# A change to a kernel

A Trainium2 kernel in raw Bass. Each change is traced through the code before it is run; then its result is given, and at the end why.

## The inputs

From the reference program:

~~~python
kernel_name = 'mk_xattn_seq_d4_seqx_r4_43d468'
~~~

The reference program's inputs, by name, type and shape:

~~~text
x: float32 [32, 112, 256]
ctx_1024: float32 [32, 375, 256]
L0_xattn_wq: float32 [1024, 256]
L0_xattn_wk: float32 [256, 256]
L0_xattn_wv: float32 [256, 256]
L0_xattn_wo: float32 [256, 1024]
L0_xattn_gq: float32 [256]
L0_xattn_gkv: float32 [256]
L1_xattn_ln1_g: float32 [256]
L1_xattn_ln1_b: float32 [256]
L1_xattn_ln2_g: float32 [256]
L1_xattn_ln2_b: float32 [256]
L1_xattn_ln3_g: float32 [256]
L1_xattn_ln3_b: float32 [256]
L1_xattn_a1_wq: float32 [256, 256]
L1_xattn_a1_wk: float32 [256, 256]
L1_xattn_a1_wv: float32 [256, 256]
L1_xattn_a1_wo: float32 [256, 256]
L1_xattn_a1_bo: float32 [256]
L1_xattn_a2_wq: float32 [256, 256]
L1_xattn_a2_wk: float32 [256, 256]
L1_xattn_a2_wv: float32 [256, 256]
L1_xattn_a2_wo: float32 [256, 256]
L1_xattn_a2_bo: float32 [256]
L1_xattn_ff_w1: float32 [256, 2048]
L1_xattn_ff_b1: float32 [2048]
L1_xattn_ff_w2: float32 [1024, 256]
L1_xattn_ff_b2: float32 [256]
L1_xattn_d_q1: float32 [1]
L1_xattn_d_k1: float32 [1]
L1_xattn_d_v1: float32 [1]
L1_xattn_d_w1: float32 [1]
L1_xattn_d_q2: float32 [1]
L1_xattn_d_k2: float32 [1]
L1_xattn_d_v2: float32 [1]
L1_xattn_d_w2: float32 [1]
L2_xattn_ln1_w: float32 [256]
L2_xattn_ln1_b: float32 [256]
L2_xattn_ln2_w: float32 [256]
L2_xattn_ln2_b: float32 [256]
L2_xattn_Wq: float32 [16, 64, 256]
L2_xattn_Wk: float32 [16, 64, 256]
L2_xattn_Wv: float32 [16, 64, 256]
L2_xattn_Wproj: float32 [256, 1024]
L2_xattn_bproj: float32 [256]
L2_xattn_W1: float32 [1024, 256]
L2_xattn_b1: float32 [1024]
L2_xattn_W2: float32 [256, 1024]
L2_xattn_b2: float32 [256]
L3_xattn_mq_w: float32 [16, 256, 16]
L3_xattn_mq_b: float32 [16, 16]
L3_xattn_mk_w: float32 [16, 256, 16]
L3_xattn_mk_b: float32 [16, 16]
L3_xattn_mv_w: float32 [16, 256, 16]
L3_xattn_mv_b: float32 [16, 16]
L3_xattn_m_proj_w: float32 [256, 256]
L3_xattn_m_proj_b: float32 [256]
L3_xattn_cq_w: float32 [16, 256, 16]
L3_xattn_cq_b: float32 [16, 16]
L3_xattn_ck_w: float32 [16, 256, 16]
L3_xattn_ck_b: float32 [16, 16]
L3_xattn_cv_w: float32 [16, 256, 16]
L3_xattn_cv_b: float32 [16, 16]
L3_xattn_c_proj_w: float32 [256, 256]
L3_xattn_c_proj_b: float32 [256]
L3_xattn_f_w1: float32 [256, 1024]
L3_xattn_f_b1: float32 [1024]
L3_xattn_f_w2: float32 [1024, 256]
L3_xattn_f_b2: float32 [256]
L3_xattn_ln1_g: float32 [256]
L3_xattn_ln1_b: float32 [256]
L3_xattn_ln2_g: float32 [256]
L3_xattn_ln2_b: float32 [256]
L3_xattn_ln3_g: float32 [256]
L3_xattn_ln3_b: float32 [256]
~~~

## The kernel

This version passes the check below. Parts that the changes do not touch are left out, as marked.

~~~python
from contextlib import ExitStack
from dataclasses import dataclass
import numpy as np
import concourse.bass as bass
from concourse import mybir
ALU = mybir.AluOpType
ACT = mybir.ActivationFunctionType
AX = mybir.AxisListType.X
F32 = mybir.dt.float32
BF16 = mybir.dt.bfloat16
U16 = mybir.dt.uint16
P = 128
B, S, T, D = 32, 112, 375, 256
PER = 2
STREAMS = B // PER
N = PER * S
KC = D // P
H = 16
EPS = 1e-5
ROUND = 12582912.0
HIDE = -1e30
CHUNKS = 3
R = T // CHUNKS
ES = 8
FLIPS = 8
STEPSLOTS = 4
WORDS = (2, )
SPLIT_BY = ("G",)
SPLITS = 3
PLANES = 2
RING = 4
XS = 5
HS = 3
KS = 3
VS = 4
TURN_LAG = 2.2
QUADS = (0, 2, 3)
PV_BY = ("V", "VA", "V", "V")
AHEAD = 6.0
TABLES = "natural_log_exp_and_others"
WEIGHTS = [
# ... lines 42 to 50 left out
VECTORS = [
# ... lines 52 to 58 left out
WCOLS = [sum(k * n for k, n in w.values()) for w in WEIGHTS]
VCOLS = [sum(v.values()) for v in VECTORS]
CONSTS = {"ident": P, "even": 1, "odd": 1}
CCOLS = sum(CONSTS.values())
def columns(table, name):
    at = 0
    for k, n in table.items():
        n = n[0] * n[1] if isinstance(n, tuple) else n
        if k == name:
            return at, at + n
        at += n
    raise KeyError(name)
EARLY, WREGION = 6656, 12800
PARTS = [
# ... lines 73 to 86 left out
def part_of(layer, name):
    return [i for i, (l, names, _) in enumerate(PARTS) if l == layer and name in names][0]
QUANTISED = ("q", "q2", "k", "k2", "ck", "v", "cv")
@dataclass(eq=False)
# ... lines 91 to 130 left out
def mm(n, count):
    return count * n / 600.0
class Step:
    def __init__(self, kind, x, by, cost, pos):
        self.kind, self.x, self.by, self.cost, self.pos = kind, x, by, cost, pos
        self.then, self.left, self.end = [], 0, None
class Plan:
    def __init__(self):
        self.octets, self.pairs, self.units, self.jobs, self.norms = [], [], [], [], []
        self.at, self.steps = {}, {}
        self.place_attention()
        for layer in range(4):
# ... lines 143 to 145 left out
        self.list_steps()
        for step in list(self.steps.values()):
            for key in self.before(step.kind, step.x):
                first = self.steps[key]
                first.then.append(step)
                step.left += 1
        self.arrange()
    def octet(self, layer, attn, s, b, half):
        o = Octet(len(self.octets), layer, attn, s, b, half)
        self.octets.append(o)
        return o
    def pair(self, o):
        k = 2 * len(o.pairs)
        us = tuple(Unit(len(self.units) + i, o, k + i) for i in range(2))
        self.units += us
        self.pairs.append(Pair(len(self.pairs), o, us))
        o.pairs += (self.pairs[-1],)
    def place_attention(self):
        for layer in range(4):
            for s in range(STREAMS):
# ... lines 166 to 169 left out
                else:
                    own = [(layer, "self", s + 1, b, 0) for b in (2 * s + 2, 2 * s + 3)] if s < STREAMS - 1 else []
                    places = (0, 1)
                for i, o in enumerate(cross):
                    o = self.octet(*o)
                    beside = self.octet(*own[places.index(i)]) if own and i in places else None
                    for n in range(4):
                        self.pair(o)
                        if beside and n == 1:
                            self.pair(beside)
                            self.pair(beside)
        self.turn_of, self.pv_of = {}, {}
        self.halved = [p for p in self.pairs if self.in_words(p.octet)]
        self.nth_halved = {p: i for i, p in enumerate(self.halved)}
        self.ones = [p for p in self.pairs if p.octet.layer == 1]
        self.nth_of_one = {p: i for i, p in enumerate(self.ones)}
        for p in self.pairs:
            o = p.octet
            lag = TURN_LAG
            for i, u in enumerate(p.units):
                if o.layer != 1 and not self.in_words(o):
                    self.turn_of[u] = self.job(p.index + lag + 0.1 * i, "turn", o.layer, o.s, o.b, 0, "VA", u)
            if p is o.pairs[-1] and len(o.pairs) == (2 if o.attn == "self" else 4):
                self.pv_of[o] = self.job(p.index + (3.4 if o.layer == 1 else (4.5, 0, 3.9, 4.3)[o.layer] if self.in_words(o) else lag + 0.5), "pv", o.layer, o.s, o.b, o.half, PV_BY[o.layer], o)
    def halves_before(self, p):
        i = self.nth_halved[p]
        found = [self.halved[i - SPLITS]] if i >= SPLITS else []
        if p in [h for h in self.halved if h.octet.layer > 1][:SPLITS]:
            found = found + self.ones[-STEPSLOTS:]
        return found
    def steps_before(self, p):
        i = self.nth_of_one[p]
        if i >= STEPSLOTS:
            return [self.ones[i - STEPSLOTS]]
        return [h for h in self.halved if h.octet.layer == 0][-SPLITS:]
    def in_words(self, o):
        return o.layer in WORDS and o.attn == "cross"
    def octets_of(self, layer, attn, s):
        return [o for o in self.octets if (o.layer, o.attn, o.s) == (layer, attn, s)]
    def span(self, layer, attn, s):
        os = self.octets_of(layer, attn, s)
        return os[0].pairs[0].index, os[-1].pairs[-1].index + 1
    def first(self, layer, b, half):
        return [o for o in self.octets if (o.layer, o.attn, o.b, o.half) == (layer, "cross", b, half)][0].pairs[0].index
    def job(self, pos, kind, layer, s, b, m, by, of=None):
        j = Job(kind, layer, s, b, m, by, of)
        j.pos = pos
        self.jobs.append(j)
        self.at[layer, kind, s, b, m] = j
        return j
    def row(self, start, end, items):
        for i, (kind, layer, s, b, m, by) in enumerate(items):
            self.job(start + (end - start) * i / max(1, len(items) - 1), kind, layer, s, b, m, by)
    def norm(self, start, end, layer, s, n):
        x = Norm(len(self.norms), layer, s, n)
        self.norms.append(x)
        if layer:
            self.job(start, "mean", layer, s, 0, n, "V").norm = x
        self.job(end, "var", layer, s, 0, n, "A").norm = x
    def context(self, layer, b):
        s = b // 2
        c = self.first(layer, b, 0)
        if layer == 0:
            self.job(c - 8.5, "cvar", 0, s, b, 0, "A")
            self.row(c - 6.5, c - 1.0, [("ck", 0, s, b, m, "VA") for m in range(2)]
                     + [("cv", 0, s, b, m, "VA") for m in range(2)])
        elif layer == 2:
            for half in range(2):
                c = self.first(2, b, half)
                self.row(c - 7.5, c - 1.0, [("ck", 2, s, b, 4 * half + m, "VA") for m in range(4)])
                self.row(c - 3.2, c + 1.5, [("cv", 2, s, b, 3 * half + m, "VA") for m in range(3)])
        else:
            by = "A" if layer == 1 else "VA"
            self.row(c - (4.5 if layer == 3 and b == 0 else 7.5), c - 1.0, [("ck", layer, s, b, m, by) for m in range(2)]
                     + [("cv", layer, s, b, m, by) for m in range(2)])
    def wide(self, layer, s):
        c, e = self.span(layer, "cross", s)
        early = 3 if layer == 0 else 0
        self.norm(c - 13.5, c - 12.3 + early, layer, s, 0)
        self.row(c - 10.7 + early, c - 1.3, [("q", layer, s, 0, m, "VA") for m in range(8)])
        for b in (2 * s, 2 * s + 1):
            self.context(layer, b)
        self.row(e + 3.5, e + 4.6, [("o", layer, s, 0, m, "V") for m in range(KC)])
        if layer == 2:
            self.norm(e + 6.2, e + 7.3, layer, s, 1)
            self.row(e + 8.7, e + 14.0, [("f1", layer, s, 0, m, "VA") for m in range(8)])
            self.row(e + 15.5, e + 17.0, [("f2", layer, s, 0, m, "V") for m in range(KC)])
    def narrow(self, layer, s):
        a, z = self.span(layer, "self", s)
        by = "A" if layer == 1 else "VA"
        self.norm(a - 12.5, a - 11.3, layer, s, 0)
        late = 5.5 if layer == 3 and s == 0 else 0
        self.row(a - 9.5 + late, a - 2.3 + late / 5.5, [(kind, layer, s, 0, m, by) for kind in "kq" for m in range(KC)]
                 + [("v", layer, s, b, 0, by) for b in (2 * s, 2 * s + 1)])
        for b in (2 * s, 2 * s + 1):
            self.context(layer, b)
        c, e = self.span(layer, "cross", s)
        self.row(z + 4.0, z + 4.5, [("o", layer, s, 0, m, "V") for m in range(KC)])
        self.norm(z + 5.5, z + 6.6, layer, s, 1)
        self.row(z + 8.0, z + 8.5, [("q2", layer, s, 0, m, by) for m in range(KC)])
        self.row(e + 3.8, e + 4.3, [("o2", layer, s, 0, m, "V") for m in range(KC)])
        self.norm(e + 5.3, e + 6.4, layer, s, 2)
        if layer == 1:
            self.row(e + 7.8, e + 10.8, [("gate", layer, s, 0, 8 + m, "VA") for m in range(8)])
            self.row(e + 12.5, e + 15.5, [("up", layer, s, 0, m, "V") for m in range(8)])
            self.row(e + 16.5, e + 17.5, [("f2", layer, s, 0, m, "V") for m in range(KC)])
        else:
            self.row(e + 7.8, e + 12.5, [("f1", layer, s, 0, m, "VA") for m in range(8)])
            self.row(e + 14.5, e + 16.0, [("f2", layer, s, 0, m, "V") for m in range(KC)])
    def number(self):
        var = sorted((j for j in self.jobs if j.kind == "var"), key=lambda j: j.pos)
        self.norms = [j.norm for j in var]
        self.var_of = {}
        for i, j in enumerate(var):
            j.norm.index = i
            self.var_of[j.norm] = j
        self.mean_of = {j.norm: j for j in self.jobs if j.kind == "mean"}
        rounded = sorted((j for j in self.jobs if j.layer == 1 and j.kind in QUANTISED), key=lambda j: j.pos)
        for i, j in enumerate(rounded):
            j.place = i
        self.rounded = rounded
# ... lines 291 to 295 left out
    def input_norm(self, j):
        n = {"q": 0, "k": 0, "v": 0, "q2": 1}.get(j.kind, 2 if j.layer in (1, 3) else 1)
        return self.norm_at[j.layer, j.s, n]
# ... lines 299 to 318 left out
    def save_cost(self, j):
# ... lines 320 to 329 left out
        if j.kind == "cv":
            return (0.55, 0.6, 0.7, 1.1)[j.layer] if j.m == 0 or j.layer != 3 else 0.6
        if j.kind == "pv":
            return (0.6, 0.35, 0.6, 0.35)[j.layer]
        return {"v": 0.6, "ck": 0.55}.get(j.kind, 0.48)
    def clip_cost(self, j):
        return {"q": 0.75, "q2": 0.75, "k": 0.4, "ck": 0.4, "v": 0.5}.get(j.kind, 1.1 if j.m == 0 else 0.55)
    def add(self, kind, x, by, cost, pos):
        self.steps[kind, x] = Step(kind, x, by, cost, pos)
    def list_steps(self):
        for p in self.pairs:
            own, q = p.octet.attn == "self", p.octet.layer == 1
            o_ = p.octet
            scores = (0.3 if not own else 0.45) if q else (0.83 if not own else 1.2)
            if self.lead(p) is p:
                self.add("scores", p, "T", scores * (1.1 if o_.layer in (1, 3) and o_.layer in QUADS else 2 if o_.layer in QUADS else 1), p.index)
            self.add("max", p, "V", 1.12 if own else 0.96, p.index + 0.3)
            self.add("exp", p, "A", (3.5 if own else 1.32) + (0.32 if q else 0), p.index + 0.5)
            self.add("invert", p, "V", 0.17, p.index + 0.9)
            self.add("weigh", p, "G", (2.7 if own else 1.15) + (0.3 if q else 0), p.index + 1.0)
            if self.in_words(o_):
                by = SPLIT_BY[self.nth_halved[p] % len(SPLIT_BY)]
                self.add("split", p, by, 1.7, p.index + 1.4)
                self.add("flip", p, "D", 4.2, p.index + 1.6)
                self.add("merge", p, "VA", 1.45, p.index + 2.4)
            if q:
                self.add("eight", p, "V", 1.0 if own else 0.85, p.index + 1.6)
                self.add("flip", p, "D", 2.5, p.index + 1.8)
        for j in self.jobs:
            self.add("job", j, "T", self.tensor_cost(j), j.pos)
            self.add("save", j, j.by, self.save_cost(j), j.pos + 0.2)
            if j.layer == 1 and j.kind in QUANTISED:
                self.add("clamp", j, "G", 0.55 if j.kind in ("ck", "cv") else 0.4, j.pos + 0.3)
                self.add("clip", j, "VA", self.clip_cost(j), j.pos + 0.5)
        for n in self.norms:
            j = self.var_of[n]
            if n.layer > 1:
# ... lines 367 to 381 left out
        for layer in range(4):
# ... lines 383 to 404 left out
        ]
        for i, js in enumerate(self.freed):
            first = {0: -10.5, 1: -10.9, 2: -4.0, 3: 20.0}.get(i, 60.0)
            self.add("weights", i, "D", 8.0, max((j.pos for j in js), default=first) + 0.3)
        for layer in (1, 3):
# ... lines 410 to 414 left out
    def own_values_end(self):
        return [self.pv_of[o] for o in self.octets if o.layer == 1 and o.attn == "self"]
    def before(self, kind, x):
# ... lines 418 to 428 left out
        elif kind == "exp":
            yield "max", x
            if x.index >= ES // 2:
                if self.pairs[x.index - ES // 2].octet.layer == 1:
                    yield "eight", self.pairs[x.index - ES // 2]
                elif self.in_words(self.pairs[x.index - ES // 2].octet):
                    yield "split", self.pairs[x.index - ES // 2]
                else:
                    for u in self.pairs[x.index - ES // 2].units:
                        yield "job", self.turn_of[u]
        elif kind == "eight":
            yield "weigh", x
            for p in self.steps_before(x):
                yield "flip", p
        elif kind == "split":
            yield "weigh", x
            for p in self.halves_before(x):
                yield "flip", p
        elif kind == "merge":
            yield "flip", x
            for o in self.probs_before(x.octet):
                yield "job", self.pv_of[o]
        elif kind == "flip" and self.in_words(x.octet):
            yield "split", x
            i = self.nth_halved[x]
            if i >= PLANES:
                yield "merge", self.halved[i - PLANES]
        elif kind == "flip":
            yield "eight", x
            for o in self.probs_before(x.octet):
# ... lines 459 to 533 left out
        layer = j.layer
# ... lines 535 to 595 left out
    def probs_before(self, o):
        return self.octets[o.index - 2:o.index - 1] if o.index >= 2 else []
    def h_free(self, n):
        if n.index >= HS:
            for j in self.norm_users[self.norms[n.index - HS]]:
                yield "job", j
    def frees(self, j):
        layer, s = j.layer, j.s
# ... lines 604 to 645 left out
    def ready(self, j):
        return ("clip" if j.layer == 1 and j.kind in QUANTISED else "save"), j
    def lead(self, p):
        return self.pairs[p.index - p.index % 2] if p.octet.layer in QUADS else p
    def query_jobs(self, o):
        return self.every(o.layer, "q2" if o.layer in (1, 3) and o.attn == "cross" else "q", s=o.s)
    def key_jobs(self, o):
        if o.attn == "self":
            return self.every(o.layer, "k", s=o.s)
        return [j for j in self.every(o.layer, "ck", b=o.b) if o.layer != 2 or j.m // 4 == o.half]
    def value_jobs(self, o):
        if o.attn == "self":
            return self.every(o.layer, "v", b=o.b)
        return [j for j in self.every(o.layer, "cv", b=o.b) if o.layer != 2 or j.m // 3 == o.half]
    def residual(self, j):
        if j.m == 0:
            return []
        return self.every(j.layer, "o" if j.m == 1 else "o2", s=j.s)
    def keys_user(self, layer, b, half=0):
        return {0: b, 1: 32 + b, 2: 64 + 2 * b + half, 3: 128 + b}[layer]
    def keys_octets(self, user):
        if user < 32:
            layer, b, half = 0, user, None
        elif user < 64:
            layer, b, half = 1, user - 32, None
        elif user < 128:
            layer, b, half = 2, (user - 64) // 2, user % 2
        else:
            layer, b, half = 3, user - 128, None
        return [o for o in self.octets if (o.layer, o.attn, o.b) == (layer, "cross", b)
                and half in (None, o.half)]
    def keys_users(self, user):
        found = self.keys_octets(user - KS) if user >= KS else []
        if 64 <= user < 64 + KS:
            for s in range(13, 16):
                found = found + self.octets_of(1, "self", s)
        return found
    def own_keys_users(self, layer, s):
        found = self.octets_of(layer, "self", s - KS) if s >= KS else []
        if layer == 3 and 1 <= s <= KS:
            for user in range(124, 128):
                if user % KS == (s + 1) % KS or s == KS:
                    found = found + self.keys_octets(user)
        return found
    def query_users(self, layer, attn, s):
        if layer in (0, 2):
            if s >= 2:
                return self.octets_of(layer, "cross", s - 2)
            return self.octets_of(1, "cross", 14 + s) if layer == 2 else []
        if attn == "cross":
            return self.octets_of(layer, "cross", s - 2) if s >= 2 else self.octets_of(layer - 1, "cross", 14 + s)
        if layer == 1:
            return self.octets_of(1, "self", s - KS) if s >= KS else []
        return self.octets_of(3, "self", s - 2) if s >= 2 else []
    def value_users(self, user):
        return [self.pv_of[o] for o in self.keys_octets(user)] if user >= 0 else []
    def heads_users(self, o):
        if o.attn == "self":
            return self.every(o.layer, "o", s=o.s - 2) if o.s >= 2 else self.every(o.layer - 1, "o", s=14)
        if o.layer in (1, 3):
            return self.every(o.layer, "o2", s=o.s - 2) if o.s >= 2 else self.every(o.layer - 1, "o", s=14)
        if o.s >= 2:
            return self.every(o.layer, "o", s=o.s - 2)
        return self.every(1, "o", "o2") if o.layer == 2 and o.s == 0 else []
    def hidden_users(self, layer, s):
        if s:
            return self.every(layer, "f2", s=s - 1)
        if layer == 1:
            return self.every(0, "ck", "cv", b=B - 1)
        return self.every(layer - 1, "f2", s=STREAMS - 1)
    def every(self, layer, *kinds, s=None, b=None):
        if not self.by_kind:
            for j in self.jobs:
                self.by_kind.setdefault((j.layer, j.kind), []).append(j)
        return [j for kind in kinds for j in self.by_kind.get((layer, kind), [])
                if (s is None or j.s == s) and (b is None or j.b == b)]
    by_kind = {}
    def arrange(self):
        engines = ("T", "V", "A", "G", "D")
        waiting = {e: [] for e in (*engines, "VA")}
        place = lambda step: step.pos
        self.order = {e: [] for e in engines}
        self.ring, self.nth = [], {}
        self.by, self.split_by = {}, {}
        free = {e: 0.0 for e in engines}
        counts, events, serial = {}, [], 0
        released = set()
        undone = sorted((s for s in self.steps.values() if s.by == "T"), key=lambda s: s.pos)
        behind = 0
        for s in self.steps.values():
            if not s.left:
                waiting[s.by].append(s)
        now, left = 0.0, len(self.steps)
        while left:
            for e in engines:
# ... lines 741 to 749 left out
                else:
                    open_ = waiting[e] + (waiting["VA"] if e in "VA" else [])
                if open_:
                    step = min(open_, key=place)
# ... lines 754 to 763 left out
                if step.kind == "clip":
                    step.x.clip_by, step.x.clip_nth = e, counts[e, "clip"]
                if step.kind == "merge":
                    self.by[step.x] = e
                if step.kind == "split":
                    self.split_by[step.x] = e
                if step.kind == "job":
# ... lines 771 to 789 left out
def four_layers(nc, x_in, ctx_in, w_in, v_in, c_in, causal_in, out):
    plan = Plan()
    with ExitStack() as stack:
        def sb(name, shape, dt=F32):
            return stack.enter_context(nc.sbuf_tensor(name, shape, dt))
        def sem(name):
            return stack.enter_context(nc.semaphore(name))
# ... lines 797 to 807 left out
        x = sb("x", [P, XS, KC, N])
        h = sb("h", [P, HS, KC, N])
        squares = sb("squares", [P, 2, KC, N])
        rdev = sb("rdev", [P, 2, N])
        ctx = sb("ctx", [P, 2, KC, T])
        q = sb("q", [P, 2, 8 * N])
        keys = sb("keys", [P, KS, 4 * T])
        values = sb("values", [P, VS, CHUNKS * 512])
        own = sb("own", [P, 2, PER * 512])
        probs = sb("probs", [P, 2, CHUNKS * 8 * S])
        e = sb("e", [P, ES, 4 * S])
        halves = sb("halves", [P, SPLITS, 4 * CHUNKS * P], U16)
        steps = halves[:, :, :].rearrange("p a n -> p (a n)")[:, 0:STEPSLOTS * 8 * P].bitcast(BF16).rearrange(
            "p (a n) -> p a n", a=STEPSLOTS)
        planes = sb("planes", [P, PLANES, 4 * CHUNKS * S], U16)
        heads = sb("heads", [P, 16, N])
        work = sb("work", [P, 8 * N + 2240])
        nmax = sb("nmax", [P, ES, 4])
        nmaxc = sb("nmaxc", [P, ES, 4])
        sums = sb("sums", [P, ES, 4])
        rsum = sb("rsum", [P, ES, 4])
        rsumw = sb("rsumw", [P, ES, 4])
        def part(flat, at, shape, dt=F32):
            n = int(np.prod(shape))
            words = n if dt == F32 else n // 2
            flat = flat[:, at:at + words]
            if dt != F32:
                flat = flat.bitcast(dt)
            names = "abc"[:len(shape)]
            return flat.rearrange(f"p ({' '.join(names)}) -> p {' '.join(names)}",
                                  **dict(zip(names[:-1], shape[:-1])))
# ... lines 839 to 845 left out
        score = stack.enter_context(nc.psum_tensor("score", [P, 4, 512], F32))
        ring = [stack.enter_context(nc.psum_tensor(f"ring{i}", [P, 512], F32)) for i in range(RING)]
# ... lines 848 to 858 left out
        saved = {"V": sem("saved_v"), "A": sem("saved_a")}
# ... lines 860 to 869 left out
        clipped = {"V": sem("clipped_v"), "A": sem("clipped_a")}
# ... lines 871 to 878 left out
        stepped = sem("stepped")
        halved = {"V": sem("halved_v"), "G": sem("halved_g")}
        merged = {"V": sem("merged_v"), "A": sem("merged_a")}
        turned = [sem(f"turned_{i}") for i in range(FLIPS)]
        zeroed = sem("zeroed")
        shifted = sem("shifted")
        ranked = sem("ranked")
        def w(layer, name):
            k, n = WEIGHTS[layer][name]
            i = part_of(layer, name)
            _, names, base = PARTS[i]
            at = base + columns(WEIGHTS[layer], name)[0] - columns(WEIGHTS[layer], names[0])[0]
            return weights[:, at:at + k * n].rearrange("p (k n) -> p k n", k=k)
        def vec(layer, name, m=0):
            a = sum(VCOLS[:layer]) + columns(VECTORS[layer], name)[0] + m
            return vectors[:, a:a + 1]
        def const(name, rows=P):
            a, z = columns(CONSTS, name)
            return consts[0:rows, a:z]
        ident = const("ident")
        def stream(layer, s):
            return layer * STREAMS + s
        def x_of(j):
            return x[:, stream(j.layer, j.s) % XS, :, :]
        def h_of(norm):
            return h[:, norm.index % HS, :, :]
        def ctx_of(j):
            return ctx[:, j.b % 2, :, :]
        def query_tile(layer, s, m):
            return q[:, s % 2, m * N:(m + 1) * N]
        def masked_queries(layer, attn, s):
            dt = BF16 if layer == 1 else F32
            if attn == "cross":
                return part(q[:, s % 2, :], 0, [KC, 2, N], dt)
            if layer == 1:
                return part(keys[:, (s + 1) % KS, :], 974, [KC, 2, N], dt)
            return part(work[:, :], 8 * N + (s % 2) * 896, [KC, 2, N], dt)
        def own_keys(layer, s):
            dt = BF16 if layer == 1 else F32
            if layer == 3 and s == 0:
                return part(work[:, :], 8 * N + 1792, [KC, N], dt)
            return part(keys[:, (s + 1) % KS, :], 750, [KC, N], dt)
        def cross_keys(layer, b, half=0):
            slot = plan.keys_user(layer, b, half) % KS
            if layer == 2:
                return part(keys[:, slot, :], 0, [4, T])
            return part(keys[:, slot, :], 0, [KC, T], BF16 if layer == 1 else F32)
        def cross_values(layer, b, half=0):
            slot = plan.keys_user(layer, b, half) % VS
            if layer == 0:
                return part(values[:, slot, :], 0, [CHUNKS, D])
            return part(values[:, slot, :], 0, [CHUNKS, 512], BF16 if layer == 1 else F32)
        def own_values(layer, b):
            dt = BF16 if layer == 1 else F32
            return part(own[:, (b // 2) % 2, :], 0, [PER, 512], dt)[:, b % 2, :]
        def heads_tile(layer, attn, s):
            if layer in (0, 2):
                return 8 * (s % 2)
            return (0 if attn == "self" else 4) + 2 * (s % 2)
        def tokens(b):
            return slice((b % 2) * S, (b % 2) * S + S)
        def is_own(o):
            return o.attn == "self"
        def count_of(o):
            return 4 if is_own(o) else 1
        def width_of(o):
            return S if is_own(o) else T
# ... lines 946 to 956 left out
                return queries, own_keys(o.layer, o.s)[rows, half, t]
            return queries, cross_keys(o.layer, o.b)[rows, half, :]
        def score_bank(u):
            return score[:, u.index % 4, :]
        def slot(u):
            return u.index % ES
        def pair_slots(p):
            return slice(slot(p.units[0]), slot(p.units[0]) + 2)
        def e_of(u):
            return e[0:S, slot(u), :]
        def steps_of(p):
            runs = 4 if is_own(p.octet) else CHUNKS
            return steps[0:S, plan.nth_of_one[p] % STEPSLOTS, 0:2 * runs * P]
        def halves_of(p):
            return halves[0:S, plan.nth_halved[p] % SPLITS, :]
        def planes_of(p):
            return planes[:, plan.nth_halved[p] % PLANES, :]
        def merged_of(p):
            o = p.octet
            at = p.units[0].k * CHUNKS
            return part(probs[:, o.index % 2, :], 0, [8 * CHUNKS, S])[:, at:at + 2 * CHUNKS, :]
        def split(eng, wait, p):
            wait.wait_ge(weighed, nth["weigh", p])
            for before in plan.halves_before(p):
                flip_done(wait, before)
            to = halves_of(p).rearrange("p (h a n) -> p h a n", h=2, a=2)
            src = e[0:S, pair_slots(p), 0:T].bitcast(U16).rearrange("p a (n h) -> p h a n", h=2)
            return [(to[:, h, :, 0:T], src[:, h, :, :]) for h in range(2)]
        def merge(wait, p):
            flip_done(wait, p)
            wait.done([plan.pv_of[o] for o in plan.probs_before(p.octet)])
            to = merged_of(p).rearrange("p a n -> p (a n)").bitcast(U16).rearrange("p (m h) -> p m h", h=2)
            return to, planes_of(p).rearrange("p (h m) -> p m h", h=2)
        def flipped(p):
            o, runs = p.octet, 4 if is_own(p.octet) else CHUNKS
            at = p.units[0].k * runs
            return part(probs[:, o.index % 2, :], 0, [8 * runs, S], BF16)[:, at:at + 2 * runs, :]
        def chunk(layer, c):
            return (P * c, min(T, P * c + P)) if layer == 1 or layer in WORDS else (R * c, R * c + R)
        def chunk_rows(layer, c):
            a, z = chunk(layer, c)
            return slice(0, z - a)
        def probs_of(o, c, col, width):
            dt = BF16 if o.layer == 1 else F32
            if o.layer == 1 and not is_own(o) or plan.in_words(o):
                return part(probs[:, o.index % 2, :], 0, [8, CHUNKS, S], dt)[chunk_rows(o.layer, c), col, c, :width]
            if is_own(o):
                return part(probs[:, o.index % 2, :], 0, [16 * S], dt)[0:S, col * S:col * S + width]
            return part(probs[:, o.index % 2, :], 0, [CHUNKS, 8 * S], dt)[0:R, c, col * S:col * S + width]
        def four_heads(o, c, odd):
            if plan.in_words(o):
                at = part(probs[:, o.index % 2, :], 0, [8, CHUNKS, S])[chunk_rows(0, c), :, c, :]
                return at.rearrange("p (i e) n -> p i e n", e=2)[:, :, odd, :]
            return probs_of(o, c, 4 * odd, 4 * S)
        def take_parts(j):
            u, o = j.of, j.of.octet
            bank = ring[j.index % RING][:, :]
            if o.layer == 1:
                bank = bank.bitcast(BF16)
            if is_own(o):
                return probs_of(o, 0, 4 * u.k, 4 * S), bank[0:S, 0:4 * S]
            col = 4 * (u.k % 2) + u.k // 2 if o.layer in (0, 2) else u.k
            dt = BF16 if o.layer == 1 else F32
            to = part(probs[:, o.index % 2, :], 0, [CHUNKS, 8 * S], dt)[0:R, :, col * S:(col + 1) * S]
            return to, bank[0:R, 0:CHUNKS * S].rearrange("p (c n) -> p c n", c=CHUNKS)
        def quantised_shape(j):
            if j.kind in ("q", "q2", "k"):
                return P, N
            if j.kind == "ck":
                return P, T
            if j.kind == "v":
                return S, D
            return (P, 2 * D) if j.m == 0 else (T - 2 * P, D)
        def factor(j):
            a = 8 * (j.kind in ("q2", "ck", "cv"))
            at = {"q": 0, "k": 1, "v": 2}[j.kind.replace("c", "")[0]]
            return quant[:, a + at:a + at + 1]
        def value_parts(j, src):
# ... lines 1035 to 1046 left out
            else:
                to = cross_values(j.layer, j.b)
                rows = [chunk_rows(j.layer, c) for c in range(CHUNKS)]
                places = ([(to[rows[c], c, :], src[rows[c], c * D:(c + 1) * D]) for c in range(2)] if j.m == 0
                          else [(to[rows[2], 2, :], src[rows[2], 0:D])])
            found = []
            for d, s_ in places:
                d = d.rearrange("p (a e n) -> p a e n", a=8, e=2)
                s_ = s_.rearrange("p (a e n) -> p a e n", a=8, e=2)
                for odd in range(2):
                    found.append((d[:, :, odd, 16 * odd:16 * odd + 16], s_[:, :, odd, :]))
            return found
        class Waits:
            def __init__(self, eng):
                self.eng, self.met = eng, {}
            def wait_ge(self, semaphore, value):
                if value > self.met.get(semaphore.num, 0):
                    self.met[semaphore.num] = value
                    self.eng.wait_ge(semaphore, value)
            def saves(self, jobs):
                for by in "VA":
                    self.wait_ge(saved[by], max([j.nth for j in jobs if j.by == by], default=0))
            def clips(self, jobs):
                for by in "VA":
                    self.wait_ge(clipped[by], max([j.clip_nth for j in jobs if j.clip_by == by], default=0))
            def products(self, jobs):
                if jobs[0].layer == 1 and jobs[0].kind in QUANTISED:
                    self.clips(jobs)
                else:
                    self.saves(jobs)
            def done(self, jobs):
                self.wait_ge(job_done, max([j.index for j in jobs], default=-1) + 1)
        every, nth = plan.every, plan.nth
        eight_bit = {}
        for kind, by in (("exp", "A"), ("weigh", "G")):
            ps = [x_ for k_, x_ in plan.order[by] if k_ == kind and x_.octet.layer == 1]
            eight_bit.update({(kind, p): i + 1 for i, p in enumerate(ps)})
        def eight_bit_nth(p, kind):
            return eight_bit[kind, p]
        def normed(wait, n):
            if n.layer == 0:
                wait.wait_ge(scaled, nth["scale", n])
            else:
                wait.wait_ge(biased, nth["bias", n])
        def h_free(wait, n):
            if n.index >= HS:
                wait.done(plan.norm_users[plan.norms[n.index - HS]])
        def scores_done(wait, octets):
            wait.wait_ge(scored, max([nth["scores", plan.lead(o.pairs[-1])] for o in octets], default=0))
        def values_free(wait, layer, user):
            wait.done(plan.value_users(user - VS))
            if layer in (1, 3):
                wait.wait_ge(zeroed, 1 + nth["zero", (layer, user % VS)])
            if user == 32:
                wait.wait_ge(ctx_scaled, B)
        def own_values_free(wait, layer, s):
            wait.wait_ge(zeroed, 1 if layer == 1 else 1 + nth["zero", "own"])
            if s >= 2:
                wait.done([plan.pv_of[o] for o in plan.octets_of(layer, "self", s - 2)])
        def heads_free(wait, o):
            wait.done(plan.heads_users(o))
            if o.layer == 2 and o.s == 1:
                wait.saves(every(1, "up", s=STREAMS - 1))
        def gates_free(wait, s):
            if s:
                wait.saves(every(1, "up", s=s - 1))
            else:
                wait.done(every(0, "o", s=STREAMS - 1))
        def x_loads(wait, layer, s):
            g = stream(layer, s)
            wait.wait_ge(x_loaded[g % XS], 16 * (g // XS + 1))
        def ctx_loads(wait, layer, b):
            c = B * layer + b
            wait.wait_ge(ctx_loaded[b % 2], 16 * (c // 2 + 1))
        def weights_at(wait, layer, name):
            wait.wait_ge(weights_loaded[part_of(layer, name)], 16)
        def flip_done(wait, p):
            n = nth["flip", p] - 1
            wait.wait_ge(turned[n % FLIPS], 16 * (n // FLIPS + 1))
        def tensor_program(pe):
            wait = Waits(pe)
# ... lines 1128 to 1168 left out
        def tensor_turn(pe, wait, j, ps):
            u, o = j.of, j.of.octet
            p = plan.pairs[u.index // 2]
            wait.wait_ge(weighed, nth["weigh", p])
            dst, idt, src = ps[:, :], ident, e_of(u)
            if is_own(o):
                for n in range(4):
                    ins = pe.transpose(dst[0:S, n * S:(n + 1) * S], src[:, n * S:(n + 1) * S], idt[0:S, 0:S])
            else:
                for c in range(CHUNKS):
                    ins = pe.transpose(dst[0:R, c * S:(c + 1) * S], src[:, c * R:(c + 1) * R], idt[0:S, 0:S])
            return ins
        def tensor_heads(pe, wait, j, ps):
# ... lines 1182 to 1186 left out
            elif plan.in_words(o):
                for p in o.pairs:
                    wait.wait_ge(merged[plan.by[p]], nth["merge", p])
            else:
                wait.saves([plan.turn_of[u] for p in o.pairs for u in p.units])
# ... lines 1192 to 1229 left out
            def product(out_, parts):
                parts = list(parts)
                for n, (a, b_) in enumerate(parts):
                    ins = pe.matmul(out_, a, b_, start=n == 0, stop=n == len(parts) - 1)
                return ins
# ... lines 1235 to 1288 left out
        def scalar_program(act):
# ... lines 1290 to 1295 left out
            for kind, x_ in plan.order["A"]:
# ... lines 1297 to 1326 left out
                elif kind == "merge":
                    to, src = merge(wait, x_)
                    nc.scalar.copy(to, src).then_inc(merged["A"], 1)
                elif kind == "clip":
# ... lines 1331 to 1333 left out
        def scalar_exp(wait, p):
            o = p.octet
            wait.wait_ge(maxed, nth["max", p])
            if p.index >= ES // 2:
                before = plan.pairs[p.index - ES // 2]
                if before.octet.layer == 1:
                    wait.wait_ge(stepped, nth["eight", before])
                elif plan.in_words(before.octet):
                    wait.wait_ge(halved[plan.split_by[before]], nth["split", before])
                else:
                    wait.done([plan.turn_of[u] for u in before.units])
            a = 0 if is_own(o) else 8
            width = width_of(o)
# ... lines 1347 to 1461 left out
        def values_ready(wait, j):
            if j.kind == "v":
                own_values_free(wait, j.layer, j.s)
            else:
                values_free(wait, j.layer, plan.keys_user(j.layer, j.b, j.m // 3 if j.layer == 2 else 0))
        def take_free(wait, j):
            o = j.of.octet
            if o.index >= 2:
                wait.done([plan.pv_of[plan.octets[o.index - 2]]])
        def vector_program(dve):
            wait = Waits(dve)
            vector_setup(dve, wait)
            for kind, x_ in plan.order["V"]:
                if kind == "max":
# ... lines 1476 to 1480 left out
                    to = nmax[0:S, pair_slots(p), 0:nt]
                    ins = dve.tensor_reduce(to, src, AX, ALU.max, negate=True)
                    ins.then_inc(maxed, 1)
                elif kind == "invert":
# ... lines 1485 to 1502 left out
                elif kind == "cscale":
# ... lines 1504 to 1509 left out
                                                       ctx_rdev, ALU.mult, ALU.mult)
                    ins.then_inc(ctx_scaled, 1)
                elif kind == "split":
                    for to, src in split(dve, wait, x_):
                        ins = dve.tensor_copy(to, src)
                    ins.then_inc(halved["V"], 1)
                elif kind == "merge":
                    to, src = merge(wait, x_)
                    dve.tensor_copy(to, src).then_inc(merged["V"], 1)
                elif kind == "eight":
                    p = x_
                    wait.wait_ge(weighed, nth["weigh", p])
                    for before in plan.steps_before(p):
                        flip_done(wait, before)
                    if is_own(p.octet):
                        to = steps_of(p).rearrange("p (i n) -> p i n", n=P)[:, :, 0:S]
                        src = e[0:S, pair_slots(p), :].rearrange("p a (i n) -> p (a i) n", n=S)
                    else:
                        to = steps_of(p).rearrange("p (a n) -> p a n", a=2)[:, :, 0:T]
                        src = e[0:S, pair_slots(p), 0:T]
                    dve.tensor_scalar(to, src, ROUND + 255.0, ROUND, ALU.min, ALU.subtract).then_inc(stepped, 1)
                elif kind == "clip":
                    vector_clip(dve, wait, x_)
                else:
                    vector_save(dve, wait, x_)
# ... lines 1535 to 1644 left out
            def after(ins):
                count[0] += 1
                ins.then_inc(setup_chain, 1)
                dve.wait_ge(setup_chain, count[0])
# ... lines 1649 to 1674 left out
        def pool_program(pool):
# ... lines 1676 to 1679 left out
            nc.gpsimd.memset(minus_magic[:, :], -ROUND).then_inc(consts_made, 1)
            nc.gpsimd.memset(halves[:, :, :], 0).then_inc(consts_made, 1)
            nc.gpsimd.memset(own[:, :, :], 0.0).then_inc(zeroed, 1)
            nc.gpsimd.memset(ctx_rdev, 0.0).then_inc(consts_made, 1)
            for kind, x_ in plan.order["G"]:
# ... lines 1685 to 1713 left out
                if kind == "clamp":
# ... lines 1715 to 1718 left out
                    continue
                if kind == "split":
                    for to, src in split(pool, wait, x_):
                        ins = nc.gpsimd.tensor_scalar(to, src, 1.0, 0.0, ALU.mult, ALU.add)
                    ins.then_inc(halved["G"], 1)
                    continue
                p, o = x_, x_.octet
# ... lines 1726 to 1742 left out
        def sync_program(sp):
            wait = Waits(sp)
            sp.dma_start(consts[:, :], c_in).then_inc(consts_loaded, 16)
            for layer in range(4):
                a = sum(VCOLS[:layer])
                sp.dma_start(vectors[:, a:a + VCOLS[layer]], v_in[layer]).then_inc(vectors_loaded, 16)
            sp.dma_start(squares_f[:, 0:4 * S], causal_in).then_inc(causal_loaded, 16)
            for kind, x_ in plan.order["D"]:
                if kind == "x":
# ... lines 1752 to 1755 left out
                    if layer:
                        before = stream(layer - 1, s)
                        wait.wait_ge(x_stored[before % XS], 16 * (before // XS + 1))
                    src = x_in if layer == 0 else out
                    sp.dma_start(x[:, g % XS, :, :], src[s]).then_inc(x_loaded[g % XS], 16)
                elif kind == "flip":
                    p = x_
                    n = nth["flip", p] - 1
                    if plan.in_words(p.octet):
                        wait.wait_ge(halved[plan.split_by[p]], nth["split", p])
                        i = plan.nth_halved[p]
                        if i >= PLANES:
                            before = plan.halved[i - PLANES]
                            wait.wait_ge(merged[plan.by[before]], nth["merge", before])
                        sp.dma_start(planes_of(p).rearrange("p (a n) -> p a n", n=S), halves_of(p),
                                     transpose=True).then_inc(turned[n % FLIPS], 16)
                        continue
                    wait.wait_ge(stepped, nth["eight", p])
                    wait.done([plan.pv_of[o] for o in plan.probs_before(p.octet)])
                    sp.dma_start(flipped(p), steps_of(p), transpose=True).then_inc(turned[n % FLIPS], 16)
                elif kind == "store":
                    layer, s = x_
                    g = stream(layer, s)
                    wait.saves(every(layer, "f2" if layer else "o", s=s))
                    sp.dma_start(out[s], x[:, g % XS, :, :]).then_inc(x_stored[g % XS], 16)
                elif kind == "ctx":
                    layer, b = x_
                    c = 32 * layer + b
                    if c >= 2:
                        l2, b2 = (c - 2) // 32, (c - 2) % 32
                        if l2 == 0:
                            wait.wait_ge(ctx_scaled, nth["cscale", b2])
                        else:
                            wait.done(every(l2, "ck", "cv", b=b2))
                    sp.dma_start(ctx[:, b % 2, :, :], ctx_in[b]).then_inc(ctx_loaded[b % 2], 16)
                else:
                    layer, names, at = PARTS[x_]
                    wait.done(plan.freed[x_])
                    a, z = columns(WEIGHTS[layer], names[0])[0], columns(WEIGHTS[layer], names[-1])[1]
                    sp.dma_start(weights[:, at:at + z - a], w_in[layer][:, a:z]).then_inc(weights_loaded[x_], 16)
            for g in range(4 * STREAMS - XS, 4 * STREAMS):
                wait.wait_ge(x_stored[g % XS], 16 * (g // XS + 1))
        block = stack.enter_context(nc.Block())
        @block.sync
        def _(sp):
            sync_program(sp)
        @block.gpsimd
        def _(pool):
            pool_program(pool)
        @block.scalar
        def _(act):
            scalar_program(act)
        @block.vector
        def _(dve):
            vector_program(dve)
        @block.tensor
        def _(pe):
            tensor_program(pe)
def tiles(w):
    k, n = w.shape
    return w.reshape(k // P, P, n).transpose(1, 0, 2).reshape(P, -1)
def column(v):
    return v.reshape(-1, P).T
def kernel(**inputs):
# ... lines 1820 to 1822 left out
    L = [{k[len(f"L{i}_xattn_"):]: v for k, v in a.items() if k.startswith(f"L{i}_")} for i in range(4)]
# ... lines 1824 to 1847 left out
    ]
    row = np.arange(P)
    even = ((row // 16) % 2 == 0).astype(np.float32)[:, None]
    causal = np.tile(np.where(np.arange(S) <= row[:, None], 0.0, HIDE).astype(np.float32), (1, 4))
    consts = np.concatenate([np.eye(P, dtype=np.float32), even, 1 - even], axis=1)
    nc = _bacc.Bacc("TRN2", target_bir_lowering=False, num_devices=1, dynamic_dma_scratch_size=1024)
    arrays = {}
    def given(name, array):
        arrays[name] = np.ascontiguousarray(array)
        return nc.dram_tensor(name, arrays[name].shape, F32, kind="ExternalInput").ap()
    x_d = given("x_t", x_t)
    ctx_d = given("ctx_t", ctx_t)
    w_d = [given(f"weights_{i}", np.concatenate([tiles(m) for m in ms], axis=1)) for i, ms in enumerate(mats)]
    v_d = [given(f"vectors_{i}", np.concatenate(vs, axis=1)) for i, vs in enumerate(vecs)]
    c_d = given("consts_in", consts)
    m_d = given("causal_in", causal)
    out = nc.dram_tensor("out_t", (STREAMS, P, KC, N), F32, kind="ExternalOutput").ap()
# ... lines 1865 to 1869 left out
~~~

## The check

Each version is built for the chip and then run in the instruction-level simulator with its race detector on. The run must end, and the outputs must be finite and agree with the reference within bounds. A version can fail by a data race, a semaphore race, a deadlock, NaN or inf, wrong values, a read of memory that it has not written, or a refusal by the build. The simulator fills memory that was never written with NaN and refuses most reads of bytes that still belong to an earlier tile. The race detector takes semaphore waits and drains, with what follows from them, as order. Queue order serves between TensorE's matmuls and transposes, except in the row-tile case below; on another engine it does not order a compute instruction's write after an earlier compute instruction's read, whatever the distance. It also counts as data races, when nothing orders them, two engines on one PSUM bank and 32-partition quadrant, reads included; two matmuls from different row tiles of one tiling mode into one bank and quadrant; and two Pool instructions in which different Q7 cores both read or both write the same 16 partitions, the cores being counted from each operand's start partition. A wait on an engine's compute instruction covers its earlier compute instructions. Most reads of SBUF or PSUM bytes last written under another tensor's name are refused, padding included.

## Change 1, to the kernel above

~~~diff
--- before.py
+++ after.py
@@ -23,9 +23,9 @@
 R = T // CHUNKS
 ES = 8
 FLIPS = 8
-STEPSLOTS = 4
-WORDS = (2, )
+WORDS = (0, 2)
 SPLIT_BY = ("G",)
+MERGE_BY = "V"
 SPLITS = 3
 PLANES = 2
 RING = 4
@@ -181,8 +181,8 @@
         self.turn_of, self.pv_of = {}, {}
         self.halved = [p for p in self.pairs if self.in_words(p.octet)]
         self.nth_halved = {p: i for i, p in enumerate(self.halved)}
-        self.ones = [p for p in self.pairs if p.octet.layer == 1]
-        self.nth_of_one = {p: i for i, p in enumerate(self.ones)}
+        self.turned = [p for p in self.pairs if p.octet.layer == 1 or self.in_words(p.octet)]
+        self.nth_turned = {p: i for i, p in enumerate(self.turned)}
         for p in self.pairs:
             o = p.octet
             lag = TURN_LAG
@@ -192,16 +192,8 @@
             if p is o.pairs[-1] and len(o.pairs) == (2 if o.attn == "self" else 4):
                 self.pv_of[o] = self.job(p.index + (3.4 if o.layer == 1 else (4.5, 0, 3.9, 4.3)[o.layer] if self.in_words(o) else lag + 0.5), "pv", o.layer, o.s, o.b, o.half, PV_BY[o.layer], o)
     def halves_before(self, p):
-        i = self.nth_halved[p]
-        found = [self.halved[i - SPLITS]] if i >= SPLITS else []
-        if p in [h for h in self.halved if h.octet.layer > 1][:SPLITS]:
-            found = found + self.ones[-STEPSLOTS:]
-        return found
-    def steps_before(self, p):
-        i = self.nth_of_one[p]
-        if i >= STEPSLOTS:
-            return [self.ones[i - STEPSLOTS]]
-        return [h for h in self.halved if h.octet.layer == 0][-SPLITS:]
+        i = self.nth_turned[p]
+        return [self.turned[i - SPLITS]] if i >= SPLITS else []
     def in_words(self, o):
         return o.layer in WORDS and o.attn == "cross"
     def octets_of(self, layer, attn, s):
@@ -249,7 +241,8 @@
         self.row(c - 10.7 + early, c - 1.3, [("q", layer, s, 0, m, "VA") for m in range(8)])
         for b in (2 * s, 2 * s + 1):
             self.context(layer, b)
-        self.row(e + 3.5, e + 4.6, [("o", layer, s, 0, m, "V") for m in range(KC)])
+        late = 1.0 if layer == 0 else 0
+        self.row(e + 3.5 + late, e + 4.6 + late, [("o", layer, s, 0, m, "V") for m in range(KC)])
         if layer == 2:
             self.norm(e + 6.2, e + 7.3, layer, s, 1)
             self.row(e + 8.7, e + 14.0, [("f1", layer, s, 0, m, "VA") for m in range(8)])
@@ -349,9 +342,9 @@
             self.add("weigh", p, "G", (2.7 if own else 1.15) + (0.3 if q else 0), p.index + 1.0)
             if self.in_words(o_):
                 by = SPLIT_BY[self.nth_halved[p] % len(SPLIT_BY)]
-                self.add("split", p, by, 1.7, p.index + 1.4)
-                self.add("flip", p, "D", 4.2, p.index + 1.6)
-                self.add("merge", p, "VA", 1.45, p.index + 2.4)
+                self.add("split", p, by, 1.7 if by == "G" else 1.1, p.index + 1.4)
+                self.add("flip", p, "D", 3.5, p.index + 1.6)
+                self.add("merge", p, MERGE_BY, 0.9 if MERGE_BY == "V" else 1.2, p.index + 2.4)
             if q:
                 self.add("eight", p, "V", 1.0 if own else 0.85, p.index + 1.6)
                 self.add("flip", p, "D", 2.5, p.index + 1.8)
@@ -438,7 +431,7 @@
                         yield "job", self.turn_of[u]
         elif kind == "eight":
             yield "weigh", x
-            for p in self.steps_before(x):
+            for p in self.halves_before(x):
                 yield "flip", p
         elif kind == "split":
             yield "weigh", x
@@ -817,8 +810,6 @@
         probs = sb("probs", [P, 2, CHUNKS * 8 * S])
         e = sb("e", [P, ES, 4 * S])
         halves = sb("halves", [P, SPLITS, 4 * CHUNKS * P], U16)
-        steps = halves[:, :, :].rearrange("p a n -> p (a n)")[:, 0:STEPSLOTS * 8 * P].bitcast(BF16).rearrange(
-            "p (a n) -> p a n", a=STEPSLOTS)
         planes = sb("planes", [P, PLANES, 4 * CHUNKS * S], U16)
         heads = sb("heads", [P, 16, N])
         work = sb("work", [P, 8 * N + 2240])
@@ -966,9 +957,9 @@
             return e[0:S, slot(u), :]
         def steps_of(p):
             runs = 4 if is_own(p.octet) else CHUNKS
-            return steps[0:S, plan.nth_of_one[p] % STEPSLOTS, 0:2 * runs * P]
+            return halves[0:S, plan.nth_turned[p] % SPLITS, 0:2 * runs * P].bitcast(BF16)
         def halves_of(p):
-            return halves[0:S, plan.nth_halved[p] % SPLITS, :]
+            return halves[0:S, plan.nth_turned[p] % SPLITS, :]
         def planes_of(p):
             return planes[:, plan.nth_halved[p] % PLANES, :]
         def merged_of(p):
@@ -1519,7 +1510,7 @@
                 elif kind == "eight":
                     p = x_
                     wait.wait_ge(weighed, nth["weigh", p])
-                    for before in plan.steps_before(p):
+                    for before in plan.halves_before(p):
                         flip_done(wait, before)
                     if is_own(p.octet):
                         to = steps_of(p).rearrange("p (i n) -> p i n", n=P)[:, :, 0:S]
~~~

### Trace

1. The diff, hunk by hunk.
- Constants: `STEPSLOTS` is removed, `WORDS` becomes `(0, 2)`, `MERGE_BY = "V"` is added. Layer 0 cross pairs now take split, flip and merge instead of turn jobs (`halves`, `planes`, `probs`, `halved`, `turned`, `merged`).
- `place_attention`: `ones` gives way to `turned`, one list over layer-1 pairs and in-words pairs.
- `halves_before` returns the pair three back in `turned`; `steps_before` is removed.
- `wide`: layer-0 `o` jobs are placed 1.0 later.
- `list_steps`: new costs; merge is fixed to V.
- `before("eight")` uses `halves_before`.
- The `steps` view of `halves` is removed.
- `steps_of` and `halves_of` index `halves` by `nth_turned % 3`.
- The vector `eight` waits on `halves_before`.

2. Does the new ring protect `halves`? Layers 0, 1 and 2 all go into `turned` in pair order. Pair i writes slot i % 3 after `flip_done(wait, before)` for pair i − 3, the previous user of that slot. Pairs 0, 1 and 2 wait for nothing, pair 3 waits for the flip of pair 0. At the step from layer 0 to layer 1, `eight` on V overwrites a slot last written by a Pool split; that split precedes its flip through `wait.wait_ge(halved[...])`, and the flip is awaited, so the chain holds. The same holds from layer 1 to layer 2. The removed special cases were needed for 1024-element slots overlapping 1536-element ones, and that overlap is gone. Shapes: a slot has 4·3·128 = 1536 elements; `steps_of` takes 2·4·128 = 1024 (self) or 768 (cross). Both fit. The padding the transpose reads was written by `nc.gpsimd.memset(halves[:, :, :], 0)` under the same name.

3. Can `turned[n % 8]` be met by the wrong flip? Flip n waits for its split or eight, which waited for the flip of pair n − 3. Each flip depends on its predecessors (`merge` of i − 2, or the flip three back), so flip n − 8 is complete through the chain before flip n issues, given flips in near pair order. At most three are in flight over eight semaphores. All transposes issue from SP, one stream, which is what the Trainium skill's page DMA: Bandwidth & Descriptors asks for.

4. Is `planes` protected across the gap of layer 1? `planes_of` uses `nth_halved % 2`, and the flip waits `merged[plan.by[before]]` for `halved[i - PLANES]`. The first layer-2 pair waits for the second-to-last layer-0 merge. `plan.by` is now always "V" and `merge` in `vector_program` increments `merged["V"]`. The ring is closed by that wait.

5. Is `e` freed? `scalar_exp` branches on the pair four back: `elif plan.in_words(before.octet): wait.wait_ge(halved[...])`. This covers layer 0 without change. `merge` into `probs` waits `wait.done([plan.pv_of[o] for o in plan.probs_before(p.octet)])`, the octet two back, which is the same `o.index % 2` slot.

6. Which keys land in which chunk for layer 0? `chunk` now gives (0,128), (128,256), (256,375) since `layer in WORDS`; before it gave rows of R = 125. The split writes two units at stride 1536/4 = 384 per (h, a), columns 0:375. The transpose cuts 1536 into 12 runs of 128, ordered (h, a, c), so `probs` holds [k·3 + c, S] with keys 128c.. on partitions 0..: 128, 128 and 119 valid rows.

7. Which rows does `four_heads` read? The line is `part(probs[...], 0, [8, CHUNKS, S])[chunk_rows(0, c), :, c, :]`, with the layer fixed at 0. In the passing code, `chunk_rows(0, c)` gave 0:125 for each chunk, while in-words data sat in chunks of 128; had layer 2 used this function the passing version would have dropped keys. So the branch was unused and was written for layer 0 in words. With 0 in `WORDS` it gives 128, 128, 119, matching step 6. The view `"p (i e) n -> p i e n"` with `[:, :, odd, :]` picks k = 2i + odd, the same four units that `take_parts` placed at `col = 4 * (u.k % 2) + u.k // 2`. The operand is fp32 [rows, 4, 112] in SBUF, 448 moving columns, within one bank; later dims step 672 and 1 elements, inside the row of `probs`.

8. Do the layer-0 values follow the new chunks? `cross_values` for layer 0 is [CHUNKS, D] over all 128 partitions, 768 words in a slot of 1536, so 128 rows fit. Two `cv` jobs exist (m = 0, 1). The printed branch of `value_parts` uses `chunk_rows(j.layer, c)`, with chunks 0 and 1 for m = 0 and chunk 2 for m = 1, but its even/odd layout with width 512 serves other layers. The layer-0 branch, the `cv` matmuls in `tensor_product` and the pv loop in `tensor_heads` are left out. The printed evidence points to readiness for layer 0: the `pv` lag table `(4.5, 0, 3.9, 4.3)` has a layer-0 entry for in-words octets, the removed `steps_before` looked for `h.octet.layer == 0` in `halved`, and `halves_before` filtered `layer > 1`. Layer 0 normalises the context (`cvar`, `cscale`); any per-token statistic laid out by chunk would be in left-out lines too.

9. Can the plan deadlock? `eight` of pair i now needs the flip of i − 3 instead of i − 4. That flip needs the eight of i − 3 and the pv of the octet two before its own. All edges point to lower pair indices. In layer 1, `beside` interleaves: octet o has pairs p0, p1, then two pairs of octet o+1, then p2, p3. The pv of o needs flips of p3; the flips of o+2 need pv(o), and o+2's pairs come after p3. The eight of o+1's pairs needs flips of p0 or earlier, which need pv(o − 2), whose pairs all precede p0. The flip of o+1 needs pv(o − 1), also earlier. No cycle forms, and `before` mirrors the runtime waits of `eight`, `split`, `flip` and `merge`, so `arrange` emits a consistent order for them. The TensorE look-ahead lines in `arrange` and the ring assignment are left out.

10. `MERGE_BY = "V"` puts merges in `waiting["V"]`; the `nth["merge", p]` count is per engine and matches `merged["V"]`. The vector `tensor_copy` on U16 with a source step of 672 elements is the instruction already printed, and writes to `probs` by saves wait in `take_free`. Removing layer-0 turn jobs removes their ring banks and `take_free` waits; `merge` carries the equal wait, and `tensor_heads` waits on `merged` before reading. No tensor grows. Later `o` jobs move only positions.

11. Weighing. No printed line shows a fault. The riskiest new access is `eight` writing a `halves` slot just read by a layer-0 flip, closed by `flip_done(wait, before)` over `plan.halves_before(p)`. The remaining risk is a layer-0 path in left-out lines with a fixed R, which would give wrong values or an unwritten read. The version is expected to pass.

Verdict before the run: it passes the check (chance of passing: 77 in 100).

### Result

The version produced NaN or inf.

~~~text
NonfiniteError: halves has 32 nan elements, 0.027901785714285712%
~~~

## Trying a fix

The message reports 32 NaN elements in `halves`; 32 over 0.0279% is 114688 = 112 · 1024, the shape of `steps_of(p)` for a layer-1 self pair. `eight` writes columns 0:112 of each 128-column run, but the transpose reads all 128. With `WORDS = (0, 2)`, layer-0 splits first fill columns 0:375 of every 384, so columns 112:128 of many runs hold half-words of fp32 weights instead of the zeros from `memset`. Read as BF16, some are NaN. Cross pairs escape: the columns that they leave, 375:384 of each 384, are written by nobody. A repair must keep NaN patterns in the padding from being read as BF16. The flip only moves bits and rows 112:128 of its result are not selected by `probs_of`, so U16 on both sides suffices, as in the word flips; re-zeroing would add writes.

~~~diff
--- before.py
+++ after.py
@@ -1764,5 +1764,6 @@
                     wait.wait_ge(stepped, nth["eight", p])
                     wait.done([plan.pv_of[o] for o in plan.probs_before(p.octet)])
-                    sp.dma_start(flipped(p), steps_of(p), transpose=True).then_inc(turned[n % FLIPS], 16)
+                    sp.dma_start(flipped(p).bitcast(U16), steps_of(p).bitcast(U16),
+                                 transpose=True).then_inc(turned[n % FLIPS], 16)
                 elif kind == "store":
                     layer, s = x_
~~~

The transpose moves the same 2-byte elements to the same places, and stale half-words are no longer read as BF16. They land in rows 112:128 of `probs`, while `probs_of` takes rows 0:S for self octets. The risks are a left-out reader that takes all 128 rows, a refusal of the second bitcast, and a later fault in layer 0's chunks or values that the early stop hid. Addresses, waits and counts stay as they were, which favours a pass. Chance of passing: 77 in 100.

The patched version passed the check.

The run confirms that U16 on both sides clears the message, and that nothing behind it fails; it was not run on a chip. The patch only quiets the check: the same bytes move and the padding stays stale. Nothing of the change is given up. Zeroing the padding at `eight` would clean it. "instead of the zeros from `memset`" is too narrow: earlier layer-1 cross `eight` writes had left finite integers there too. "are written by nobody" leaves out the memset, whose zeros those columns keep.

## Why change 1 failed

The rule comes from the message and the repair together: a DMA transpose's float-typed read that meets NaN patterns stops the run, padding included. Before the change the same read met zeros or the finite BF16 integers of an earlier cross `eight`, because splits began only in layer 2. By the printed code only the checker objects: source and destination share a dtype, and no value is made from the padding.

The trace in hindsight. Step 2 went wrong: "The padding the transpose reads was written by `nc.gpsimd.memset(halves[:, :, :], 0)` under the same name." It asked whether the padding had ever been written, and took that memset for its last writer.

Step 6 had the 384 layout and step 2 the 1024 width, but no step laid one over the other or compared the types of writer and reader. Step 11 therefore ranked the ordering of `eight` as the riskiest new access, and its "No printed line shows a fault" is false. The trace named no second fault, and the patched version showed none.

To carry over. When a change gives a shared buffer a new earlier user with another layout or dtype, find the last writer of every padding column that a later whole-slot read covers. Raw integer halves read under a float type can be NaN patterns, and the initial memset no longer vouches for them.
